# A change to a kernel

A Trainium2 kernel in raw Bass. Each change is traced through the code before it is run; then its result is given, and at the end why.

## The inputs

The reference program's inputs, by name, type and shape:

~~~text
x: float32 [16, 112, 256]
ctx_1024: float32 [16, 375, 256]
mask_1x1xSxS2_ik0: int32 [1, 1, 112, 375]
L0_attn_Wq: float32 [256, 256]
L0_attn_bq: float32 [256]
L0_attn_Wk: float32 [256, 256]
L0_attn_bk: float32 [256]
L0_attn_Wv: float32 [256, 256]
L0_attn_bv: float32 [256]
L0_attn_Wo: float32 [256, 256]
L0_attn_bo: float32 [256]
L0_attn_W_cross: float32 [16, 16, 16]
L0_attn_shift_weights: float32 [16, 8]
L0_attn_gate: float32 [16]
L0_xattn_w_q: float32 [256, 256]
L0_xattn_w_k: float32 [256, 256]
L0_xattn_w_v: float32 [256, 256]
L0_xattn_w_o: float32 [256, 256]
L0_ffn_w_gate: float32 [704, 256]
L0_ffn_w_up: float32 [704, 256]
L0_ffn_w_down: float32 [256, 704]
~~~

## The kernel

This version passes the check below. Parts that the changes do not touch are left out, as marked.

~~~python
from contextlib import ExitStack
import concourse.bass as bass
from concourse import mybir
F32 = mybir.dt.float32
# ... lines 5 to 11 stand in the diff
P = 128
B, S, D = 16, 112, 256
SC = 375
H, HD = 16, 16
PAIRS = H // 2
BIG = 2
GROUPS, GH = 4, 4
KC = 3
CK = P
KEYS = [min(CK, SC - c * CK) for c in range(KC)]
SCP = KC * CK
DT = D // P
HALF = P // 2
VW = 32
MS = 8
I = 704
IH = I // 2
IC = 6
ILAST = I - (IC - 1) * P
GU = 2 * I // P
BLK = 16
# ... lines 33 to 39 stand in the diff
PROB_ORDER = ["X0.0", "X1.0", "X0.1", "X1.1", "X0.2", "X1.2", "A0", "A1", "X2.0", "X3.0", "A2", "A3",
              "X2.1", "X3.1", "X2.2", "X3.2"]
MISC_ORDER = ["hT0", "hT1", "q", "down", "A.mT", "k", "X.xT", "v", "gate0", "up0", "gate1", "up1", "A.out",
              "A.att", "K0", "A.o", "X.out", "V0", "X.att", "K1", "A.xT", "V1", "X.mT", "X.o", "A.q", "V2"]
STAGES = {"front": 2, "selfa": 1, "context": 1, "cross": 0, "crosspv": -1, "ctail": -1, "ffn": -2, "ftail": -3}
STAGE_OF = {label: stage for stage, labels in (
    ("front", "q k v"), ("context", "K0 K1 V0 V1 V2"), ("ctail", "X.out X.att X.o"),
    ("ffn", "X.xT gate0 up0 gate1 up1"), ("ftail", "hT0 hT1 down")) for label in labels.split()}
# ... lines 48 to 54 stand in the diff
    if label[0] == "A":
        return "selfa"
    return "crosspv" if label[1].isdigit() and "." in label else "cross"
class Batch:
    def __init__(self, k, c):
        self.k, self.c = k, c
    def times(self, per, plus=0):
        n = per * self.c + plus
        return n if self.k is None else self.k * (2 * per) + n
    def round(self, per, plus=0):
        n = per * (self.c // 2) + plus
        return n if self.k is None else self.k * per + n
# ... lines 67 to 76 left out
class Ring:
    def __init__(self, order, full, taken, prep=False):
        self.order, self.full, self.taken = order, full, taken
        self.first, n = {}, 0
        self.labels = {}
        for ph in PHASES:
            if isinstance(ph, str):
                labels = PREP.get(ph, []) if prep else []
            else:
                live = stages(Batch(None, ph))
                labels = [x for x in order if stage_of(x) in live]
# ... lines 88 to 97 left out
    def wait_free(self, eng, slot, label, after=()):
        bank, _ = self.at(slot, label)
        need = {}
        for x, more in [(label, 0)] + [(x, 1) for x in after]:
            p, before = self.at(slot, x)
            static = self.at(Batch(None, slot.c) if isinstance(slot, Batch) else slot, x)[1] + more
            if p not in need or static > need[p][0]:
                need[p] = (static, before + more)
        for p, (static, count) in need.items():
            if static > 0:
                eng.wait_ge(self.taken[p], count)
        return bank
    def wait_full(self, eng, slot, label):
        bank, before = self.at(slot, label)
        eng.wait_ge(self.full[bank], before + 1)
        return bank
    def wait_taken(self, eng, slot, label):
        bank, before = self.at(slot, label)
        eng.wait_ge(self.taken[bank], before + 1)
class Chain:
    def __init__(self, sem, per):
        self.sem, self.per, self.n = sem, per, 0
    def done(self, ins):
        ins.then_inc(self.sem, 1)
        self.n += 1
    def wait(self, eng, batch):
        eng.wait_ge(self.sem, batch.times(self.per, self.n))
    def end(self):
        assert self.n == self.per, (self.sem, self.n, self.per)
        self.n = 0
def decoder_layer(nc, x, xT, ctxT, mask, wq, wkT, wvT, woT, bq, bk, bv, bo, wc, shift, gate,
                  xwqT, xwkT, xwvT, xwoT, wgu, wd, out):
    with ExitStack() as ctx:
        def sb(name, shape, dt=F32):
            return ctx.enter_context(nc.sbuf_tensor(name, shape, dt))
        def sem(name):
            return ctx.enter_context(nc.semaphore(name))
        ident = sb("ident", [P, P])
# ... lines 136 to 142 stand in the diff
        shift_a = sb("shift_a", [P, P], BF16)
        move_x = sb("move_x", [P, H, S], BF16)
        move_a = sb("move_a", [P, H, S], BF16)
        mT = sb("mT", [H, 2, S])
# ... lines 147 to 151 left out
        woT_s = sb("woT_s", [P, DT, D])
        xwqT_s = sb("xwqT_s", [P, DT, D])
        xwkT_s = sb("xwkT_s", [P, DT, D])
        xwvT_s = sb("xwvT_s", [P, DT, D])
        xwoT_s = sb("xwoT_s", [P, DT, D])
# ... lines 157 to 163 stand in the diff
        gate_s = sb("gate_s", [P, DT])
        row_i = sb("row_i", [P, 1], I32)
        rowf_i = sb("rowf_i", [P, 2], I32)
# ... lines 167 to 179 left out
        wdT = sb("wdT", [P, IC, D])
        xT_s = sb("xT_s", [P, 2, DT, S])
# ... lines 182 to 190 stand in the diff
        xq_parts = sb("xq_parts", [P, 2, 2, DT, P], F16)
        xk_parts = sb("xk_parts", [P, 2, 2, DT, SCP], F16)
# ... lines 193 to 196 left out
        aV = sb("aV", [S, 2, H, VW])
# ... lines 198 to 200 left out
        junk = sb("junk", [S, 2, SC], BF16)
# ... lines 202 to 209 left out
        res = sb("res", [S, 3, D])
        stats = sb("stats", [S, 3, 6])
# ... lines 212 to 217 stand in the diff
        x2 = sb("x2", [S, 2, D])
        xq = sb("xq", [S, D])
        xqT = sb("xqT", [P, DT, S])
        th = sb("th", [S, 2, IH])
        gat = sb("gat", [S, 2, IH])
        hb = sb("hb", [S, I])
        hq = sb("hq", [S, I])
        hqT = sb("hqT", [P, IC, S])
# ... lines 226 to 236 stand in the diff
        aq_dram, ak_dram = scratch("aq_dram", P), scratch("ak_dram", P)
        xq_dram, xk_dram = scratch("xq_dram", P), scratch("xk_dram", SCP)
# ... lines 239 to 243 left out
        misc = [bank("misc0"), bank("misc1")]
        def pair(name):
            return [sem(f"{name}0"), sem(f"{name}1")]
# ... lines 247 to 253 stand in the diff
        y_out = pair("y_out")
        consts = sem("consts")
        rows = sem("rows")
        gate_exp = sem("gate_exp")
# ... lines 258 to 279 stand in the diff
            for i in range(-2, B + 3):
                slot(Batch(None, i))
                after(i)
        def wait_if(eng, s, value):
            if not (isinstance(value, int) and value <= 0):
                eng.wait_ge(s, value)
        @block.sync
        def _(sp):
            def prep():
                for t in range(DT):
                    heads = slice(t * (P // HD), (t + 1) * (P // HD))
                    sp.dma_start(shift_s[:, t, :], shift[heads, :].unsqueeze(1).to_broadcast([P // HD, HD, MS])).then_inc(w_mix, 16)
                    sp.dma_start(gate_s[:, t:t + 1], gate[heads, :].unsqueeze(1).to_broadcast([P // HD, HD, 1])).then_inc(w_mix, 16)
                sp.dma_start(wc_s[:], wc.rearrange("(t p) g -> p t g", p=P)).then_inc(w_mix, 16)
                sp.dma_start(wq_n[:], wq.rearrange("(t p) d -> p t d", p=P)).then_inc(w_mix, 16)
                sp.dma_start(bq_n[:], bq).then_inc(w_mix, 16)
                load_xT(Batch(None, 0))
# ... lines 297 to 303 stand in the diff
                load_x(Batch(None, 0))
                sp.dma_start(wgu_n[:], wgu.rearrange("(t p) d -> p t d", p=P)).then_inc(w_gu, 16)
            def after(i):
                if i != -2:
# ... lines 308 to 314 stand in the diff
            def load_xT(b):
                sp.dma_start(xT_s[:, b.par], xT.rearrange("(t p) s -> p t s", p=P)[:, :, bass.ds(b.times(S), S)]).then_inc(xT_in[b.par], 16)
            def load_x(b):
                sp.dma_start(x_s[:, b.par], x[bass.ds(b.times(S), S), :]).then_inc(x_in[b.par], 16)
            def load_ctx(b):
                sp.dma_start(ctxT_s[:, b.par], ctxT.rearrange("(t p) s -> p t s", p=P)[:, :, bass.ds(b.times(SC), SC)]).then_inc(ctx_in[b.par], 16)
            def put(b, parts, dram, out_sem, in_sem, key):
                wait_if(sp, in_sem[b.par], b.round(16))
                sp.nop(nofuse=True)
                for a in range(2):
                    src = parts[HALF * a:HALF * a + HALF, b.par].rearrange("p r t s -> p r (t s)")
# ... lines 326 to 336 left out
            def slot(i):
                live = stages(i)
# ... lines 339 to 343 left out
                if i.k is not None or 1 <= (i + 2).c < B:
# ... lines 345 to 348 left out
                    if i.k is not None or i.c >= 0:
                        miscs.wait_full(sp, i + -1, "V2")
                        sp.nop(nofuse=True)
# ... lines 352 to 361 stand in the diff
                    get(b, aq_dram, aQ, aq_out, aq_in, apv_done)
                if "ftail" in live:
                    b = live["ftail"]
                    sp.wait_ge(x_ready[2], b.times(1, 1))
                    sp.nop(nofuse=True)
                    sp.dma_start(out[bass.ds(b.times(S), S), :], y[:, b.par]).then_inc(y_out[b.par], 16)
                if "context" in live:
                    sp.wait_ge(xk_lo, live["context"].times(2, 2))
                    sp.nop(nofuse=True)
# ... lines 371 to 377 stand in the diff
            run(sp, prep, after, slot)
            for s in y_out:
# ... lines 380 to 383 left out
        def _(pool):
            def prep():
# ... lines 386 to 405 left out
                for tile in (move_x, move_a):
                    pool.affine_select(out=tile[:], in_=tile[:], compare_op=ALU.not_equal, fill=1.0, base=-H,
                                       pattern=[[0, H], [-1, S]], channel_multiplier=1).then_inc(consts, 1)
                pool.wait_ge(consts, 19)
                pool.memset(shift_a[0:H], 1.0).then_inc(consts, 1)
                pool.memset(half[:], -0.5).then_inc(consts, 1)
# ... lines 412 to 426 stand in the diff
                n, dst, done = (1, move_x, xdiag_ready) if cross else (0, move_a, adiag_ready)
                heads = slice(GH * g, GH * g + GH)
                pool.tensor_tensor(dst[0:H, heads, :], mT[:, n].unsqueeze(1).to_broadcast([H, GH, S]),
                                   negeye[:, heads].unsqueeze(2).to_broadcast([H, GH, S]), ALU.mult).then_inc(done, 1)
# ... lines 431 to 449 stand in the diff
                if ct:
                    power(1, ct)
# ... lines 452 to 458 stand in the diff
                return act.activation(dst, src, ACT.Identity, **kw)
            def prep():
                act.wait_ge(w_mix, 16 * 7)
                act.activation(sige[:], gate_s[:], ACT.Exp, scale=-1.0).then_inc(gate_exp, 1)
                m = miscs.wait_full(act, "prep", "wq")
# ... lines 464 to 469 stand in the diff
                    m = miscs.wait_full(act, f"after{i}", label)
                    if label[0] == "g":
                        n = min(2, GU - 2 * f) * P
                        copy(wguT[:, :, 2 * f * P:2 * f * P + n],
                             misc[m][:].rearrange("p (t o) -> p t o", t=DT)[:, :, 0:n]).then_inc(miscs.taken[m], 1)
# ... lines 475 to 481 left out
            def exp_self(i, b, g):
                m = probs.wait_full(act, i, f"A{g}")
                wait_if(act, apv_done, b.times(GROUPS, g - 1))
                act.activation(aP[:, g % 2], prob[m][0:S, 0:GH * S].rearrange("p (h q) -> p h q", h=GH),
                               ACT.Exp).then_inc(probs.taken[m], 1)
            def exp_cross(i, b, g, c):
                if c == 0:
                    wait_if(act, xpv_done, b.times(GROUPS, g - 1))
                m = probs.wait_full(act, i, f"X{g}.{c}")
# ... lines 491 to 503 stand in the diff
                copy(kcf[:, t], misc[m][:, 0:SC]).then_inc(miscs.taken[m], 1)
                miscs.wait_taken(act, i, f"K{t}")
                if t == 0:
                    wait_if(act, xk_out, b.times(64, -64))
                copy(xk_parts[:, b.par, 0, t, 0:SC], kcf[:, t]).then_inc(xk_hi, 1)
            def ctxv(i, b, c):
                m = miscs.wait_full(act, i, f"V{c}")
                wait_if(act, xpv_done, b.times(GROUPS, -GROUPS))
# ... lines 512 to 522 stand in the diff
            def pv_out(b, pv, pv_done, dst, ready):
                act.wait_ge(pv_done, b.times(GROUPS, GROUPS))
                copy(dst[:, b.par], pv[:, 0:GROUPS * S].rearrange("p (g q) -> p g q", g=GROUPS)).then_inc(ready, 1)
            def take(i, label, dst, n=DT):
                m = miscs.wait_full(act, i, label)
                copy(dst, misc[m][:, 0:n * S].rearrange("p (t s) -> p t s", t=n)).then_inc(miscs.taken[m], 1)
# ... lines 529 to 535 left out
            def slot(i):
                live = stages(i)
                fr, a, kv, c, p, ct, f, ft = (live.get(n) for n in STAGES)
# ... lines 539 to 552 left out
                if fr:
                    k_hi(i, fr)
                if p:
                    exp_cross(i, p, 0, 2)
# ... lines 557 to 562 stand in the diff
                if f:
                    tanh(i, f, 0)
# ... lines 565 to 586 left out
                if ct:
                    take(i, "X.att", xattT[:])
# ... lines 589 to 594 stand in the diff
                if c:
                    maxima(i, 1, "X.mT")
# ... lines 597 to 600 left out
            run(act, prep, turned_weights, slot)
# ... lines 602 to 629 stand in the diff
                last(dve.tensor_tensor(dst.rearrange("p (n k) -> p n k", k=BLK), t1.rearrange("p (n k) -> p n k", k=BLK),
                                       qscale[0:n, 0:nb].unsqueeze(2).to_broadcast([n, nb, BLK]), ALU.mult))
            count = [0]
            def step(ins):
                count[0] += 1
                ins.then_inc(prep_c, 1)
                dve.wait_ge(prep_c, count[0])
            def prep():
# ... lines 638 to 652 left out
                for t in range(DT):
# ... lines 654 to 656 left out
                    dve.tensor_tensor(blockdiag[:, t].rearrange("p a g n -> p a n g"),
                                      mix[:, t].unsqueeze(1).unsqueeze(1).to_broadcast([P, 2, GH, HD]),
                                      headsel[:].rearrange("p (a n) -> p a n", a=2).unsqueeze(3).to_broadcast([P, 2, GH, HD]),
                                      ALU.mult).then_inc(diag_ready, 1)
                m = miscs.wait_full(dve, "prep", "bq")
                dve.tensor_copy(bq_s[:], misc[m][:, 0:DT]).then_inc(miscs.taken[m], 1)
                miscs.wait_taken(dve, "prep", "bq")
                dve.wait_ge(w_qk, 16 * 5)
                dve.wait_ge(consts, 23)
# ... lines 666 to 671 stand in the diff
            def masks():
                dve.wait_ge(w_mask, 32)
                step(dve.tensor_scalar(maskbias[:], mask_i, 0, NEG, ALU.is_equal, ALU.mult))
                step(dve.memset(shift_x[:], 0.0))
# ... lines 676 to 683 stand in the diff
                    v, nb = wgu_n[:, 2 * f:2 * f + n].rearrange("p t d -> p (t d)"), n * D // BLK
                else:
                    v, nb = wd_n[:, f - 6], I // BLK
                if part is scale_blocks:
                    dve.wait_ge(w_gu if f < 6 else w_dn, 16)
                part(v, v, 1.0, P, nb, step, lambda: None, lambda ins: ins.then_inc(wfq, 1))
# ... lines 690 to 694 left out
            def max_self(i, b, g):
                m = scores.wait_full(dve, i, f"A{g}")
                dve.tensor_reduce(amax[:, b.par, GH * g:GH * g + GH],
                                  score[m][0:S, 0:GH * S].rearrange("p (h k) -> p h k", h=GH),
                                  AX.X, ALU.max).then_inc(scores.taken[m], 1)
            def max_cross(i, b, pair):
                for h in HEAD_PAIRS[pair]:
                    m = scores.wait_full(dve, i, f"X{h}")
# ... lines 703 to 739 stand in the diff
                c_norm[n].done(dve.reciprocal(rsum[:, n], v[:, :, HD]))
                c_norm[n].wait(dve, b)
                dve.tensor_tensor(att[:, n], v[:, :, 0:HD], rsum[:, n].unsqueeze(2).to_broadcast([S, H, HD]),
                                  ALU.mult).then_inc(miscs.taken[m], 1)
                c_norm[n].end()
            def add_residual(i, n, label, add):
                m = miscs.wait_full(dve, i, label)
                dve.tensor_tensor(res[:, n], misc[m][0:S, 0:D], add, ALU.add).then_inc(miscs.taken[m], 1)
# ... lines 748 to 756 left out
            def layernorm(b, n, dst):
                dve.wait_ge(rstd_ready[n], b.times(1, 1))
                dve.tensor_scalar(dst, res[:, n], mv[:, n, 0:1], rstd[:, n], ALU.subtract,
                                  ALU.mult).then_inc(x_ready[n], 1)
            def quant_x(b, part):
                c = c_quant[0]
                if part is scale_blocks:
                    dve.wait_ge(x_ready[1], b.times(1, 1))
                part(x2[:, b.par], xq[:], 1.0, S, D // BLK, c.done, lambda: c.wait(dve, b),
                     lambda ins: ins.then_inc(xq_ready, 1))
                if part is round_blocks:
                    c.end()
# ... lines 769 to 785 left out
            def slot(i):
                live = stages(i)
                fr, a, kv, c, p, ct, f, ft = (live.get(n) for n in STAGES)
# ... lines 789 to 791 left out
                if f:
                    layernorm(f, 1, x2[:, f.par])
                    quant_x(f, scale_blocks)
# ... lines 795 to 822 stand in the diff
                if c:
# ... lines 824 to 841 left out
                    max_cross(i, c, 6)
# ... lines 843 to 848 stand in the diff
                if a:
# ... lines 850 to 858 stand in the diff
                if kv:
                    ctxk_lo(i, kv, 0)
                if f:
                    quant_h(f, 1, divide_blocks)
                if kv:
                    ctxk_lo(i, kv, 1)
                if ct:
                    dve.wait_ge(kept, ct.times(1, 1))
                    add_residual(i, 1, "X.o", x1kept[:, ct.par])
                if f:
                    quant_h(f, 1, round_blocks)
                if ct:
                    moments(i, ct, 1, "X.o")
# ... lines 872 to 876 left out
        def _(pe):
            def prep():
# ... lines 879 to 881 left out
                for dt in range(DT):
                    for t in range(DT):
                        mm = pe.matmul(misc[m][:, dt * D + t * P:dt * D + (t + 1) * P], wq_n[:, t, dt * P:(dt + 1) * P],
# ... lines 885 to 887 left out
                for t in range(DT):
                    mm = pe.matmul(misc[m][:, t:t + 1], blockdiag[:, t].rearrange("p a g n -> p (a g n)"), bq_n[:, t:t + 1],
                                   start=True, stop=True)
                mm.then_inc(miscs.full[m], 1)
                miscs.wait_taken(pe, "prep", "wq")
                pe.wait_ge(w_qk, 16 * 5)
            def turn_weights(i):
# ... lines 895 to 900 stand in the diff
                    if label[0] == "g":
                        pe.wait_ge(wfq, f + 1)
                        for t in range(DT):
                            for n in range(min(2, GU - 2 * f)):
                                mm = pe.transpose(misc[m][:, t * D + n * P:t * D + (n + 1) * P],
# ... lines 906 to 909 left out
                    for c in range(2):
                        k = P if 2 * f + c < IC - 1 else ILAST
                        for t in range(DT):
                            mm = pe.transpose(misc[m][0:k, c * D + t * P:c * D + (t + 1) * P],
# ... lines 914 to 917 left out
            def scores_self(i, b, big):
# ... lines 919 to 925 left out
                for n in range(GH):
                    for a in range(2):
                        rows_ = slice(HALF * a, HALF * a + HALF)
                        mm = pe.matmul(score[m[a]][:, n * S:(n + 1) * S], aQ[rows_, b.par, DT * n + big, :],
# ... lines 930 to 987 left out
            def project(i, label, weightT, actT, n, after=()):
                m = miscs.wait_free(pe, i, label, after)
                for t in range(DT):
                    for c in range(DT):
                        mm = pe.matmul(misc[m][:, t * n:(t + 1) * n], weightT[:, c, t * P:(t + 1) * P], actT[:, c, :],
                                       start=(c == 0), stop=(c == DT - 1))
                mm.then_inc(miscs.full[m], 1)
            def project_rows(i, label, actT, weightT, rows_, cols, after=()):
                m = miscs.wait_free(pe, i, label, after)
                for c in range(DT):
                    mm = pe.matmul(misc[m][0:rows_, 0:cols], actT(c), weightT(c), start=(c == 0), stop=(c == DT - 1))
# ... lines 999 to 1007 left out
            def ctx_k(i, b, t):
# ... lines 1009 to 1011 left out
                for c in range(DT):
                    mm = pe.matmul(misc[m][:, 0:SC], xwkT_s[:, c, t * P:(t + 1) * P], ctxT_s[:, b.par, c, :],
                                   start=(c == 0), stop=(c == DT - 1))
                mm.then_inc(miscs.full[m], 1)
            def ctx_v(i, b, n):
                lo, k = n * CK, KEYS[n]
                project_rows(i, f"V{n}", lambda c: ctxT_s[:, b.par, c, lo:lo + k], lambda c: xwvT_s[:, c], k, D)
            def turn_out(i, b, label, src, ready):
                m = miscs.wait_free(pe, i, label)
                pe.wait_ge(ready, b.times(1, 1))
                for g in range(GROUPS):
                    mm = pe.transpose(misc[m][0:S, g * P:(g + 1) * P], src[:, b.par, g, :], ident[:])
                mm.then_inc(miscs.full[m], 1)
            def turn(i, label, src, chunks, free, after=()):
                m = miscs.wait_free(pe, i, label, after)
                for n, c in enumerate(chunks):
# ... lines 1028 to 1040 stand in the diff
            def down(i, b):
                m = miscs.wait_free(pe, i, "down", after=("hT0", "hT1"))
                for c in range(IC):
                    k = P if c < IC - 1 else ILAST
                    mm = pe.matmul(misc[m][0:S, 0:D], hqT[0:k, c, :], wdT[0:k, c, :], start=(c == 0), stop=(c == IC - 1))
                mm.then_inc(miscs.full[m], 1)
            def slot(i):
                live = stages(i)
                fr, a, kv, c, p, ct, f, ft = (live.get(n) for n in STAGES)
# ... lines 1050 to 1122 left out
                    scores_cross(i, c, 5)
                if a:
# ... lines 1125 to 1131 stand in the diff
                if c:
                    scores_cross(i, c, 6)
                if a:
                    project_rows(i, "A.o", lambda c: aattT[:, c], lambda c: woT_s[:, c], S, D, after=("A.att",))
# ... lines 1136 to 1141 left out
                if ct:
                    turn(i, "X.att", att[:, 1].rearrange("p h d -> p (h d)"), range(DT), D, after=("X.out",))
# ... lines 1144 to 1150 stand in the diff
                    turn_max(i, c, "X.mT", xmax)
                if ct:
                    project_rows(i, "X.o", lambda c: xattT[:, c], lambda c: xwoT_s[:, c], S, D, after=("X.att",))
# ... lines 1154 to 1160 left out
def kernel(**inputs):
# ... lines 1162 to 1165 left out
    order = np.arange(D).reshape(2 * DT, GH, HD).transpose(0, 2, 1).reshape(D)
    laid = {
        "x": a["x"].reshape(B * S, D),
        "xT": a["x"].reshape(B * S, D).T,
# ... lines 1170 to 1176 stand in the diff
        "xwoT": a["L0_xattn_w_o"].T,
        "wgu": np.concatenate([a["L0_ffn_w_gate"], a["L0_ffn_w_up"]], axis=0), "wd": a["L0_ffn_w_down"],
# ... lines 1179 to 1189 left out
~~~

## The check

Each version is built for the chip and then run in the instruction-level simulator with its race detector on. The run must end, and the outputs must be finite and agree with the reference within bounds. A version can fail by a data race, a semaphore race, a deadlock, NaN or inf, wrong values, a read of memory that it has not written, or a refusal by the build. The simulator fills memory that was never written with NaN and refuses most reads of bytes that still belong to an earlier tile. The race detector takes semaphore waits and drains, with what follows from them, as order. Queue order serves between TensorE's matmuls and transposes, except in the row-tile case below; on another engine it does not order a compute instruction's write after an earlier compute instruction's read, whatever the distance. It also counts as data races, when nothing orders them, two engines on one PSUM bank and 32-partition quadrant, reads included; two matmuls from different row tiles of one tiling mode into one bank and quadrant; and two Pool instructions in which different Q7 cores both read or both write the same 16 partitions, the cores being counted from each operand's start partition. A wait on an engine's compute instruction covers its earlier compute instructions. Most reads of SBUF or PSUM bytes last written under another tensor's name are refused, padding included.

## Change 1, to the kernel above

~~~diff
--- before.py
+++ after.py
@@ -5,7 +5,7 @@
 BF16 = mybir.dt.bfloat16
 F16 = mybir.dt.float16
 I32 = mybir.dt.int32
-U32 = mybir.dt.uint32
+U16 = mybir.dt.uint16
 ALU = mybir.AluOpType
 ACT = mybir.ActivationFunctionType
 AX = mybir.AxisListType
@@ -33,7 +33,7 @@
 NEG = -1.0e30
 EPS = 1e-5
 SCALE = float(HD) ** -0.5
-TIE = 1.0 + 2.0 ** -22
+TIE = 1.0 - 2.0 ** -22
 ROUND = 0.75 * 2.0 ** 23
 HEAD_PAIRS = [(8 * g + n, 8 * g + 4 + n) for g in range(BIG) for n in range(GH)]
 SCORE_ORDER = ["A0", "A1", "A2", "A3"] + [f"X{h}" for heads in HEAD_PAIRS for h in heads]
@@ -48,7 +48,7 @@
 QUANT_AFTER = {-2: [0, 1]}
 QUANT_WITHIN = {-1: [2, 3], 0: [4, 5], 1: [6, 7]}
 TURN_AFTER = {-1: ["gu0", "gu1", "gu2"], 0: ["gu3", "gu4"], 1: ["gu5"], 2: ["dn0", "dn1", "dn2"]}
-PREP = {"prep": ["wq", "bq"], **{f"after{i}": labels for i, labels in TURN_AFTER.items()}}
+PREP = {"prep": ["wq", "bq"], "after-2": ["bo"], **{f"after{i}": labels for i, labels in TURN_AFTER.items()}}
 def stage_of(label):
     if label in STAGE_OF:
         return STAGE_OF[label]
@@ -136,7 +136,6 @@
         identb = sb("identb", [S, P], BF16)
         negeye = sb("negeye", [H, H], F32)
         alive = sb("alive", [S, 1])
-        alive_eye = sb("alive_eye", [S, S])
         causal4 = sb("causal4", [S, GH, S], BF16)
         maskbias = sb("maskbias", [S, SC], BF16)
         shift_x = sb("shift_x", [P, SCP], BF16)
@@ -157,7 +156,7 @@
         bq_n = sb("bq_n", [P, DT])
         bq_s = sb("bq_s", [P, DT])
         bk_s = sb("bk_s", [P, DT])
-        bv_s = sb("bv_s", [S, D])
+        bv_s = sb("bv_s", [P, DT])
         bo_s = sb("bo_s", [S, D])
         wc_s = sb("wc_s", [P, DT, HD])
         shift_s = sb("shift_s", [P, DT, MS])
@@ -182,9 +181,6 @@
         x_s = sb("x_s", [S, 2, D])
         xres = sb("xres", [S, 2, D])
         ctxT_s = sb("ctxT_s", [P, 2, DT, SC])
-        qf = sb("qf", [P, 2, DT, S])
-        kf = sb("kf", [P, DT, S])
-        qcf = sb("qcf", [P, DT, S])
         kcf = sb("kcf", [P, DT, SC])
         aq_parts = sb("aq_parts", [P, 2, 2, DT, P], F16)
         ak_parts = sb("ak_parts", [P, 2, 2, DT, P], F16)
@@ -212,6 +208,8 @@
         mv = sb("mv", [S, 3, 2])
         veps = sb("veps", [S, 3, 1])
         rstd = sb("rstd", [S, 3, 1])
+        lnscale = sb("lnscale", [S, 1])
+        lnshift = sb("lnshift", [S, 3, 1])
         x1 = sb("x1", [S, 2, D])
         x1kept = sb("x1kept", [S, 2, D])
         x1T = sb("x1T", [P, DT, S])
@@ -226,11 +224,10 @@
         y = sb("y", [S, 2, D])
         NB = max(2 * D, I) // BLK
         qt1 = sb("qt1", [P, NB * BLK])
-        qt2 = sb("qt2", [P, NB * BLK])
-        mask_i, mask_t_i = qt1[0:S, 0:SC].bitcast(I32), qt2[:, 0:SC].bitcast(I32)
+        qt2 = sb("qt2", [P, NB * BLK], BF16)
+        mask_i, mask_t_i = qt1[0:S, 0:SC].bitcast(I32), sb("mask_t", [P, SC], I32)[:]
         qamax = sb("qamax", [P, NB])
         qscale = sb("qscale", [P, NB])
-        qties = sb("qties", [P, NB])
         qinv = sb("qinv", [P, NB])
         def scratch(name, width):
             return nc.dram_tensor(name, (2, 2, 4, HD, GH, DT, width), F16, kind="Internal").ap()
@@ -247,7 +244,8 @@
         scores = Ring(SCORE_ORDER, pair("score_full"), pair("score_taken"))
         probs = Ring(PROB_ORDER, pair("prob_full"), pair("prob_taken"))
         miscs = Ring(MISC_ORDER, pair("misc_full"), pair("misc_taken"), prep=True)
-        w_mix, w_qk, w_x, w_gu, w_dn, w_mask = (sem(n) for n in ("w_mix", "w_qk", "w_x", "w_gu", "w_dn", "w_mask"))
+        w_mix, w_qk, w_x, w_wo, w_gu, w_dn, w_mask = (sem(n) for n in ("w_mix", "w_qk", "w_x", "w_wo", "w_gu", "w_dn",
+                                                                     "w_mask"))
         xT_in, x_in, ctx_in = pair("xT_in"), pair("x_in"), pair("ctx_in")
         aq_out, ak_out, xq_out, xk_out = sem("aq_out"), sem("ak_out"), sem("xq_out"), sem("xk_out")
         aq_in, ak_in, xq_in, xk_in = pair("aq_in"), pair("ak_in"), pair("xq_in"), pair("xk_in")
@@ -258,22 +256,25 @@
         prep_c = sem("prep_c")
         diag_ready = sem("diag_ready")
         mask_ready = sem("mask_ready")
+        bo_ready = sem("bo_ready")
         wfq = sem("wfq")
         xres_ready, kept = sem("xres_ready"), sem("kept")
         aq_hi, aq_lo, ak_hi, ak_lo = (sem(n) for n in ("aq_hi", "aq_lo", "ak_hi", "ak_lo"))
-        xq_hi, xq_lo, xk_hi, xk_lo = (sem(n) for n in ("xq_hi", "xq_lo", "xk_hi", "xk_lo"))
+        xq_hi, xk_hi, xk_lo = (sem(n) for n in ("xq_hi", "xk_hi", "xk_lo"))
         adiag_ready, xdiag_ready = sem("adiag_ready"), sem("xdiag_ready")
         aexp, xexp = sem("aexp"), sem("xexp")
         apv_done, xpv_done = sem("apv_done"), sem("xpv_done")
         aoT_ready, xoT_ready = sem("aoT_ready"), sem("xoT_ready")
         var_ready = [sem(f"var_ready{n}") for n in range(3)]
         rstd_ready = [sem(f"rstd_ready{n}") for n in range(3)]
+        scale_ready = sem("scale_ready")
+        shift_ready = [sem(f"shift_ready{n}") for n in range(3)]
         x_ready = [sem(f"x_ready{n}") for n in range(3)]
         xq_ready, hq_ready = sem("xq_ready"), sem("hq_ready")
         tanh_ready = sem("tanh_ready")
         c_norm = [Chain(sem("c_norm0"), 1), Chain(sem("c_norm1"), 1)]
         c_ln = [Chain(sem(f"c_ln{n}"), 2) for n in range(3)]
-        c_quant = [Chain(sem("c_quantx"), 9), Chain(sem("c_quanth0"), 9), Chain(sem("c_quanth1"), 9)]
+        c_quant = [Chain(sem("c_quantx"), 8), Chain(sem("c_quanth0"), 8), Chain(sem("c_quanth1"), 8)]
         block = ctx.enter_context(nc.Block())
         def run(eng, prep, after, slot):
             prep()
@@ -297,7 +298,7 @@
                 sp.dma_start(wkT_s[:], wkT.rearrange("(t p) d -> p t d", p=P)).then_inc(w_qk, 16)
                 sp.dma_start(bk_s[:], bk).then_inc(w_qk, 16)
                 sp.dma_start(wvT_s[:], wvT.rearrange("(t p) d -> p t d", p=P)).then_inc(w_qk, 16)
-                sp.dma_start(bv_s[:], bv.partition_broadcast(S)).then_inc(w_qk, 16)
+                sp.dma_start(bv_s[:], bv).then_inc(w_qk, 16)
                 sp.dma_start(bo_s[:], bo.partition_broadcast(S)).then_inc(w_qk, 16)
                 sp.dma_start(mask_i, mask).then_inc(w_mask, 16)
                 sp.dma_start(mask_t_i[H:P, :], mask).then_inc(w_mask, 16)
@@ -308,7 +309,8 @@
                     return
                 load_xT(Batch(None, 1))
                 load_ctx(Batch(None, 0))
-                for dst, src in ((woT_s, woT), (xwqT_s, xwqT), (xwkT_s, xwkT), (xwvT_s, xwvT)):
+                sp.dma_start(woT_s[:], woT.rearrange("(t p) d -> p t d", p=P)).then_inc(w_wo, 16)
+                for dst, src in ((xwqT_s, xwqT), (xwkT_s, xwkT), (xwvT_s, xwvT)):
                     sp.dma_start(dst[:], src.rearrange("(t p) d -> p t d", p=P)).then_inc(w_x, 16)
                 sp.dma_start(wd_n[:], wd.rearrange("(t p) d -> p t d", p=P)).then_inc(w_dn, 16)
                 sp.dma_start(xwoT_s[:], xwoT.rearrange("(t p) d -> p t d", p=P)).then_inc(w_x, 16)
@@ -352,10 +354,14 @@
                     load_ctx(b)
                 if "front" in live:
                     b = live["front"]
-                    sp.wait_ge(ak_lo, b.times(1, 1))
+                    sp.wait_ge(ak_lo, b.times(DT - 1, DT - 1))
+                    sp.nop(nofuse=True)
+                    miscs.wait_taken(sp, i, "k")
                     sp.nop(nofuse=True)
                     put(b, ak_parts, ak_dram, ak_out, ak_in, True)
-                    sp.wait_ge(aq_lo, b.times(1, 1))
+                    sp.wait_ge(aq_lo, b.times(DT - 1, DT - 1))
+                    sp.nop(nofuse=True)
+                    miscs.wait_taken(sp, i, "q")
                     sp.nop(nofuse=True)
                     put(b, aq_parts, aq_dram, aq_out, aq_in, False)
                     get(b, ak_dram, aK, ak_out, ak_in, apv_done)
@@ -371,7 +377,7 @@
                     put(live["context"], xk_parts, xk_dram, xk_out, xk_in, True)
                     get(live["context"], xk_dram, xK, xk_out, xk_in, xpv_done)
                 if "selfa" in live:
-                    sp.wait_ge(xq_lo, live["selfa"].times(1, 1))
+                    miscs.wait_taken(sp, i, "A.q")
                     sp.nop(nofuse=True)
                     put(live["selfa"], xq_parts, xq_dram, xq_out, xq_in, False)
                     get(live["selfa"], xq_dram, xQ, xq_out, xq_in, xpv_done)
@@ -412,15 +418,19 @@
                 pool.memset(aV[:], 1.0).then_inc(consts, 1)
                 pool.memset(xV[:], 1.0).then_inc(consts, 1)
                 pool.wait_ge(w_qk, 16 * 5)
+            def after(i):
+                if i == -2:
+                    pool.wait_ge(mask_ready, 1)
+                    miscs.wait_taken(pool, "after-2", "bo")
             def residual(b):
                 pool.wait_ge(x_in[b.par], b.round(16, 16))
                 wait_if(pool, x_ready[0], b.times(1, -1))
+                pool.nop(nofuse=True)
                 pool.tensor_tensor(xres[:, b.par], x_s[:, b.par], bo_s[:], ALU.add).then_inc(xres_ready, 1)
             def keep_x1(b):
-                pool.wait_ge(x_ready[0], b.times(1, 1))
                 wait_if(pool, x_ready[1], b.times(1, -1))
-                pool.nop(nofuse=True)
-                pool.tensor_copy(x1kept[:, b.par], x1[:, b.par]).then_inc(kept, 1)
+                pool.tensor_scalar(x1kept[:, b.par], res[:, 0], mv[:, 0, 0:1], rstd[:, 0], ALU.subtract,
+                                   ALU.mult).then_inc(kept, 1)
             def diagonal(i, b, g, cross):
                 if g == 0:
                     miscs.wait_taken(pool, i, "X.mT" if cross else "A.mT")
@@ -431,19 +441,33 @@
             def power(n, b):
                 pool.wait_ge(var_ready[n], b.times(1, 1))
                 pool.tensor_tensor(rstd[:, n], veps[:, n], half[:], ALU.pow).then_inc(rstd_ready[n], 1)
+            def shifts(n, b):
+                pool.wait_ge(rstd_ready[n], b.times(1, 1))
+                scale = rstd[:, n]
+                if n == 0:
+                    wait_if(pool, x_ready[0], b.times(1, 0))
+                    pool.nop(nofuse=True)
+                    pool.tensor_tensor(lnscale[:], rstd[:, 0], alive[:], ALU.mult).then_inc(scale_ready, 1)
+                    pool.wait_ge(scale_ready, b.times(1, 1))
+                    scale = lnscale[:]
+                elif n == 2:
+                    wait_if(pool, x_ready[2], b.times(1, 0))
+                    pool.nop(nofuse=True)
+                pool.tensor_scalar(lnshift[:, n], mv[:, n, 0:1], scale, -1.0, ALU.mult, ALU.mult).then_inc(shift_ready[n], 1)
             def slot(i):
                 live = stages(i)
                 fr, a, kv, c, p, ct, f, ft = (live.get(n) for n in STAGES)
-                if c:
-                    keep_x1(c)
                 if a:
                     residual(a)
                     for g in range(GROUPS):
                         diagonal(i, a, g, False)
                 if ft:
                     power(2, ft)
+                    shifts(2, ft)
                 if a:
                     power(0, a)
+                    shifts(0, a)
+                    keep_x1(a)
                 if c:
                     diagonal(i, c, 0, True)
                     diagonal(i, c, 1, True)
@@ -452,7 +476,7 @@
                 if c:
                     diagonal(i, c, 2, True)
                     diagonal(i, c, 3, True)
-            run(pool, prep, lambda i: None, slot)
+            run(pool, prep, after, slot)
         @block.scalar
         def _(act):
             def copy(dst, src, **kw):
@@ -464,6 +488,7 @@
                 copy(wqT_s[:], misc[m][:].rearrange("p (t o) -> p t o", t=DT)).then_inc(miscs.taken[m], 1)
                 act.wait_ge(w_qk, 16 * 5)
                 act.wait_ge(consts, 23)
+                miscs.wait_taken(act, "prep", "bq")
             def turned_weights(i):
                 for label in TURN_AFTER.get(i, ()):
                     f = int(label[2:])
@@ -491,13 +516,19 @@
                 act.activation(xP[0:KEYS[c], g % 2, c], prob[m][0:KEYS[c], 0:GH * S].rearrange("p (h q) -> p h q", h=GH),
                                ACT.Exp).then_inc(probs.taken[m], 1)
             def q_hi(i, b):
-                miscs.wait_taken(act, i, "q")
+                m = miscs.wait_full(act, i, "q")
                 wait_if(act, aq_out, b.times(64, -64))
-                copy(aq_parts[:, b.par, 0, :, 0:S], qf[:, b.par]).then_inc(aq_hi, 1)
+                for t in range(DT):
+                    copy(aq_parts[:, b.par, 0, t, 0:S], misc[m][:, t * S:(t + 1) * S], bias=bq_s[:, t:t + 1]).then_inc(aq_hi, 1)
             def k_hi(i, b):
-                miscs.wait_taken(act, i, "k")
+                m = miscs.wait_full(act, i, "k")
                 wait_if(act, ak_out, b.times(64, -64))
-                copy(ak_parts[:, b.par, 0, :, 0:S], kf[:]).then_inc(ak_hi, 1)
+                for t in range(DT):
+                    copy(ak_parts[:, b.par, 0, t, 0:S], misc[m][:, t * S:(t + 1) * S], bias=bk_s[:, t:t + 1]).then_inc(ak_hi, 1)
+            def v_self(i, b):
+                m = miscs.wait_full(act, i, "v")
+                wait_if(act, apv_done, b.times(GROUPS, -GROUPS))
+                copy(aV[:, b.par, :, 0:HD], misc[m][0:S, 0:D].rearrange("p (h d) -> p h d", h=H)).then_inc(miscs.taken[m], 1)
             def ctxk_hi(i, b, t):
                 m = miscs.wait_full(act, i, f"K{t}")
                 wait_if(act, xk_lo, b.times(2, t - 1))
@@ -512,11 +543,12 @@
                 copy(xV[0:KEYS[c], b.par, c, :, 0:HD], misc[m][0:KEYS[c], 0:D].rearrange("p (h d) -> p h d", h=H)).then_inc(miscs.taken[m], 1)
             def xq_hi_(i, b):
                 m = miscs.wait_full(act, i, "A.q")
-                wait_if(act, xq_lo, b.times(1, 0))
-                copy(qcf[:], misc[m][:, 0:DT * S].rearrange("p (t s) -> p t s", t=DT), scale=SCALE).then_inc(miscs.taken[m], 1)
-                miscs.wait_taken(act, i, "A.q")
                 wait_if(act, xq_out, b.times(64, -64))
-                copy(xq_parts[:, b.par, 0, :, 0:S], qcf[:]).then_inc(xq_hi, 1)
+                copy(xq_parts[:, b.par, 0, :, 0:S], misc[m][:, 0:DT * S].rearrange("p (t s) -> p t s", t=DT),
+                     scale=SCALE).then_inc(xq_hi, 1)
+            def layernorm(b, n, dst):
+                act.wait_ge(shift_ready[n], b.times(1, 1))
+                copy(dst, res[:, n], scale=lnscale[:] if n == 0 else rstd[:, n], bias=lnshift[:, n]).then_inc(x_ready[n], 1)
             def maxima(i, n, label):
                 m = miscs.wait_full(act, i, label)
                 copy(mT[:, n], misc[m][0:H, 0:S]).then_inc(miscs.taken[m], 1)
@@ -557,6 +589,12 @@
                     exp_cross(i, p, 1, 2)
                 if f:
                     take(i, "X.xT", xqT[:])
+                if ft:
+                    wait_if(act, y_out[ft.par], ft.round(16))
+                    act.nop(nofuse=True)
+                    layernorm(ft, 2, y[:, ft.par])
+                if fr:
+                    v_self(i, fr)
                 if a:
                     exp_self(i, a, 0)
                     exp_self(i, a, 1)
@@ -589,6 +627,7 @@
                 if kv:
                     ctxk_hi(i, kv, 1)
                 if a:
+                    layernorm(a, 0, x1[:, a.par])
                     take(i, "A.xT", x1T[:])
                 if kv:
                     ctxv(i, kv, 1)
@@ -602,28 +641,27 @@
         @block.vector
         def _(dve):
             def scale_blocks(v, dst, factor, n, nb, done, wait, last):
-                a, s, t, r = (z[0:n, 0:nb] for z in (qamax, qscale, qties, qinv))
+                a, s, r = (z[0:n, 0:nb] for z in (qamax, qscale, qinv))
                 done(dve.tensor_reduce(a, v.rearrange("p (n k) -> p n k", k=BLK), AX.X, ALU.max,
                                        apply_absolute_value=True))
                 wait()
                 done(dve.tensor_scalar(s, a, factor / 6.0, 1e-12, ALU.mult, ALU.max))
                 wait()
-                done(dve.tensor_scalar(t, s, TIE / factor, None, ALU.mult))
-                wait()
-                done(dve.reciprocal(r, t))
+                done(dve.reciprocal(r, s))
             def divide_blocks(v, dst, factor, n, nb, done, wait, last):
                 t1, t2 = qt1[0:n, 0:nb * BLK], qt2[0:n, 0:nb * BLK]
                 wait()
                 done(dve.tensor_tensor(t1.rearrange("p (n k) -> p n k", k=BLK), v.rearrange("p (n k) -> p n k", k=BLK),
                                        qinv[0:n, 0:nb].unsqueeze(2).to_broadcast([n, nb, BLK]), ALU.mult))
                 wait()
-                done(dve.tensor_scalar(t2.bitcast(U32), t1.bitcast(U32), 0x7F800000, None, ALU.bitwise_and))
+                done(dve.tensor_scalar(t2.bitcast(U16), t1.bitcast(U16).rearrange("p (n k) -> p n k", k=2)[:, :, 1],
+                                       0x7F80, None, ALU.bitwise_and))
                 wait()
-                done(dve.tensor_scalar(t2, t2, 1.0, ROUND, ALU.max, ALU.mult))
+                done(dve.tensor_scalar(t2, t2, 1.0 / factor, ROUND * factor, ALU.max, ALU.mult))
             def round_blocks(v, dst, factor, n, nb, done, wait, last):
                 t1, t2 = qt1[0:n, 0:nb * BLK], qt2[0:n, 0:nb * BLK]
                 wait()
-                done(dve.tensor_tensor(t1, t1, t2, ALU.add))
+                done(dve.scalar_tensor_tensor(out=t1, in0=t1, scalar=TIE * factor, in1=t2, op0=ALU.mult, op1=ALU.add))
                 wait()
                 done(dve.tensor_tensor(t1, t1, t2, ALU.subtract))
                 wait()
@@ -666,6 +704,8 @@
             def after(i):
                 if i == -2:
                     masks()
+                    m = miscs.wait_full(dve, "after-2", "bo")
+                    dve.tensor_tensor(bo_s[:], bo_s[:], misc[m][0:S, 0:D], ALU.add).then_inc(miscs.taken[m], 1)
                 for f in QUANT_AFTER.get(i, ()):
                     for part in (scale_blocks, divide_blocks, round_blocks):
                         quant_part(f, part)
@@ -676,8 +716,7 @@
                 step(dve.tensor_scalar(shift_x[:, 0:SC], mask_t_i, 0, NEG, ALU.is_equal, ALU.mult))
                 step(dve.memset(shift_x[0:H], 1.0))
                 step(dve.tensor_scalar(junk[:, 0], mask_i, 0, None, ALU.not_equal))
-                step(dve.tensor_reduce(alive[:], junk[:, 0], AX.X, ALU.max))
-                dve.tensor_scalar(alive_eye[:], ident[0:S, 0:S], alive[:, 0:1], None, ALU.mult).then_inc(mask_ready, 1)
+                dve.tensor_reduce(alive[:], junk[:, 0], AX.X, ALU.max).then_inc(mask_ready, 1)
             def quant_part(f, part):
                 if f < 6:
                     n = min(2, GU - 2 * f)
@@ -703,37 +742,33 @@
                     dve.nop(nofuse=True)
                     dve.tensor_tensor_reduce(junk[:, m], score[m][0:S, 0:SC], maskbias[:], 1.0, -3.0e38, ALU.add, ALU.max,
                                              xmax[:, b.par, h:h + 1]).then_inc(scores.taken[m], 1)
-            def q_lo(i, b, first):
-                if first:
-                    m = miscs.wait_full(dve, i, "q")
-                    dve.tensor_tensor(qf[:, b.par], misc[m][:, 0:DT * S].rearrange("p (t s) -> p t s", t=DT),
-                                      bq_s[:].unsqueeze(2).to_broadcast([P, DT, S]), ALU.add).then_inc(miscs.taken[m], 1)
-                    return
-                dve.wait_ge(aq_hi, b.times(1, 1))
-                dve.tensor_tensor(aq_parts[:, b.par, 1, :, 0:S], qf[:, b.par], aq_parts[:, b.par, 0, :, 0:S],
-                                  ALU.subtract).then_inc(aq_lo, 1)
-            def k_lo(i, b, first):
-                if first:
-                    m = miscs.wait_full(dve, i, "k")
-                    dve.tensor_tensor(kf[:], misc[m][:, 0:DT * S].rearrange("p (t s) -> p t s", t=DT),
-                                      bk_s[:].unsqueeze(2).to_broadcast([P, DT, S]), ALU.add).then_inc(miscs.taken[m], 1)
-                    return
-                dve.wait_ge(ak_hi, b.times(1, 1))
-                dve.tensor_tensor(ak_parts[:, b.par, 1, :, 0:S], kf[:], ak_parts[:, b.par, 0, :, 0:S],
-                                  ALU.subtract).then_inc(ak_lo, 1)
-            def v_self(i, b):
-                m = miscs.wait_full(dve, i, "v")
-                wait_if(dve, apv_done, b.times(GROUPS, -GROUPS))
-                dve.tensor_tensor(aV[:, b.par, :, 0:HD], misc[m][0:S, 0:D].rearrange("p (h d) -> p h d", h=H),
-                                  bv_s[:].rearrange("p (h d) -> p h d", h=H), ALU.add).then_inc(miscs.taken[m], 1)
+            def q_lo(i, b):
+                m = miscs.wait_full(dve, i, "q")
+                for t in range(DT):
+                    dve.wait_ge(aq_hi, b.times(DT, t + 1))
+                    lo = dve.scalar_tensor_tensor(out=aq_parts[:, b.par, 1, t, 0:S], in0=misc[m][:, t * S:(t + 1) * S],
+                                                  scalar=bq_s[:, t:t + 1], in1=aq_parts[:, b.par, 0, t, 0:S], op0=ALU.add,
+                                                  op1=ALU.subtract)
+                    lo.then_inc(*((aq_lo, 1) if t < DT - 1 else (miscs.taken[m], 1)))
+            def k_lo(i, b):
+                m = miscs.wait_full(dve, i, "k")
+                for t in range(DT):
+                    dve.wait_ge(ak_hi, b.times(DT, t + 1))
+                    lo = dve.scalar_tensor_tensor(out=ak_parts[:, b.par, 1, t, 0:S], in0=misc[m][:, t * S:(t + 1) * S],
+                                                  scalar=bk_s[:, t:t + 1], in1=ak_parts[:, b.par, 0, t, 0:S], op0=ALU.add,
+                                                  op1=ALU.subtract)
+                    lo.then_inc(*((ak_lo, 1) if t < DT - 1 else (miscs.taken[m], 1)))
             def ctxk_lo(i, b, t):
                 dve.wait_ge(xk_hi, b.times(2, t + 1))
                 dve.tensor_tensor(xk_parts[:, b.par, 1, t, 0:SC], kcf[:, t], xk_parts[:, b.par, 0, t, 0:SC],
                                   ALU.subtract).then_inc(xk_lo, 1)
             def xq_lo_(i, b):
+                m = miscs.wait_full(dve, i, "A.q")
                 dve.wait_ge(xq_hi, b.times(1, 1))
-                dve.tensor_tensor(xq_parts[:, b.par, 1, :, 0:S], qcf[:], xq_parts[:, b.par, 0, :, 0:S],
-                                  ALU.subtract).then_inc(xq_lo, 1)
+                dve.scalar_tensor_tensor(out=xq_parts[:, b.par, 1, :, 0:S],
+                                         in0=misc[m][:, 0:DT * S].rearrange("p (t s) -> p t s", t=DT), scalar=SCALE,
+                                         in1=xq_parts[:, b.par, 0, :, 0:S], op0=ALU.mult,
+                                         op1=ALU.subtract).then_inc(miscs.taken[m], 1)
             def normalise(i, b, n, label):
                 m = miscs.wait_full(dve, i, label)
                 v = misc[m][0:S].rearrange("p (h d) -> p h d", h=H)
@@ -795,28 +830,25 @@
                 if a:
                     max_self(i, a, 2)
                     max_self(i, a, 3)
+                if f:
+                    quant_x(f, divide_blocks)
                 if fr:
-                    q_lo(i, fr, True)
-                if f:
-                    quant_x(f, divide_blocks)
+                    q_lo(i, fr)
+                if f:
                     quant_x(f, round_blocks)
                 if ft:
+                    wait_if(dve, x_ready[2], ft.times(1, 0))
+                    dve.nop(nofuse=True)
                     add_residual(i, 2, "down", x2[:, ft.par])
                     moments(i, ft, 2, "down")
                 if fr:
-                    k_lo(i, fr, True)
-                    q_lo(i, fr, False)
-                    k_lo(i, fr, False)
-                    v_self(i, fr)
+                    k_lo(i, fr)
                 quant_within(i, 0)
                 quant_within(i, 1)
                 quant_within(i, 2)
                 if c:
                     max_cross(i, c, 0)
                     max_cross(i, c, 1)
-                if ft:
-                    wait_if(dve, y_out[ft.par], ft.round(16))
-                    layernorm(ft, 2, y[:, ft.par])
                 if f:
                     gate_(i, f, 0)
                     up(i, f, 0)
@@ -843,6 +875,10 @@
                 quant_within(i, 3)
                 if a:
                     dve.wait_ge(xres_ready, a.times(1, 1))
+                    wait_if(dve, x_ready[0], a.times(1, 0))
+                    dve.nop(nofuse=True)
+                    wait_if(dve, kept, a.times(1, 0))
+                    dve.nop(nofuse=True)
                     add_residual(i, 0, "A.o", xres[:, a.par])
                 if ct:
                     normalise(i, ct, 1, "X.out")
@@ -850,9 +886,6 @@
                     moments(i, a, 0, "A.o")
                 if c:
                     max_cross(i, c, 7)
-                if a:
-                    wait_if(dve, kept, a.times(1, -1))
-                    layernorm(a, 0, x1[:, a.par])
                 quant_within(i, 4)
                 if f:
                     quant_h(f, 1, scale_blocks)
@@ -895,6 +928,12 @@
                 if i == -2:
                     pe.wait_ge(consts, 23)
                     pe.wait_ge(mask_ready, 1)
+                    pe.wait_ge(w_wo, 16)
+                    m = miscs.wait_free(pe, "after-2", "bo")
+                    for c in range(DT):
+                        mm = pe.matmul(misc[m][0:S, 0:D], bv_s[:, c:c + 1].to_broadcast([P, S]), woT_s[:, c],
+                                       start=(c == 0), stop=(c == DT - 1))
+                    mm.then_inc(miscs.full[m], 1)
                 for label in TURN_AFTER.get(i, ()):
                     f = int(label[2:])
                     m = miscs.wait_free(pe, f"after{i}", label)
@@ -1028,13 +1067,9 @@
                     k = min(P, free - c * P)
                     mm = pe.transpose(misc[m][0:k, n * S:(n + 1) * S], src[:, c * P:c * P + k], ident[0:S, 0:S])
                 mm.then_inc(miscs.full[m], 1)
-            def turn_alive(i, b):
+            def turn_x1(i, b):
                 pe.wait_ge(x_ready[0], b.times(1, 1))
-                m = miscs.wait_free(pe, i, "A.xT")
-                for t in range(DT):
-                    mm = pe.matmul(misc[m][:, t * S:(t + 1) * S], x1[:, b.par, t * P:(t + 1) * P], alive_eye[:],
-                                   start=True, stop=True)
-                mm.then_inc(miscs.full[m], 1)
+                turn(i, "A.xT", x1[:, b.par], range(DT), D)
             def gate_up(i, b, what, u):
                 lo = (I if what == "up" else 0) + u * IH
                 project_rows(i, f"{what}{u}", lambda c: xqT[:, c], lambda c: wguT[:, c, lo:lo + IH], S, IH)
@@ -1125,7 +1160,7 @@
                     turn(i, "A.att", att[:, 0].rearrange("p h d -> p (h d)"), range(DT), D, after=("A.out",))
                 if kv:
                     if i.k is None and kv.c == 0:
-                        pe.wait_ge(w_x, 16 * 5)
+                        pe.wait_ge(w_x, 16 * 4)
                     ctx_k(i, kv, 0)
                 if p:
                     pv_cross(i, p, 1, 2)
@@ -1144,7 +1179,7 @@
                 if kv:
                     ctx_k(i, kv, 1)
                 if a:
-                    turn_alive(i, a)
+                    turn_x1(i, a)
                 if kv:
                     ctx_v(i, kv, 1)
                 if c:
@@ -1170,7 +1205,7 @@
         "ctxT": a["ctx_1024"].reshape(B * SC, D).T,
         "mask": a["mask_1x1xSxS2_ik0"].reshape(S, SC),
         "wq": a["L0_attn_Wq"], "wkT": a["L0_attn_Wk"][order].T, "wvT": a["L0_attn_Wv"].T, "woT": a["L0_attn_Wo"].T,
-        "bq": a["L0_attn_bq"].reshape(DT, P).T, "bk": a["L0_attn_bk"][order].reshape(DT, P).T, "bv": a["L0_attn_bv"], "bo": a["L0_attn_bo"],
+        "bq": a["L0_attn_bq"].reshape(DT, P).T, "bk": a["L0_attn_bk"][order].reshape(DT, P).T, "bv": a["L0_attn_bv"].reshape(DT, P).T, "bo": a["L0_attn_bo"],
         "wc": a["L0_attn_W_cross"].reshape(H * HD, HD), "shift": a["L0_attn_shift_weights"],
         "gate": a["L0_attn_gate"].reshape(H, 1),
         "xwqT": a["L0_xattn_w_q"][order].T, "xwkT": a["L0_xattn_w_k"][order].T, "xwvT": a["L0_xattn_w_v"].T,
~~~

### Trace

1. Hunks in order.
 - U32 becomes U16, and TIE becomes 1 - 2^-22.
 - The misc ring gains "bo" in phase "after-2".
 - alive_eye, qf, kf, qcf and qties go. bv_s becomes [P, DT]. lnscale and lnshift are new.
 - qt2 becomes bf16, and mask_t is its own tile.
 - w_wo is split from w_x. bo_ready, scale_ready and shift_ready are new, xq_lo goes, and the quant chains go from 9 to 8.
 - SP: the bv load changes, and the front and selfa puts use new waits.
 - Pool: after(-2), residual, keep_x1 from res/mv/rstd, and shifts.
 - Act: q_hi and k_hi read PSUM per t, v_self moves here, xq_hi_ reads PSUM, and layernorms 0 and 2 move here.
 - DVE: quant parts, the bo fold, the masks tail, q_lo/k_lo/xq_lo_ read PSUM, and waits before add_residual.
 - PE: the bo matmul, turn_x1 and the w_x count.
 - Host: bv layout.

2. Counts.
 - w_x now gets xwqT, xwkT, xwvT and xwoT, four loads, and PE waits 16 * 4.
 - w_qk still gets wkT, bk, wvT, bv and bo, five loads, and the waits are 16 * 5.
 - w_wo gets one load and PE waits 16.
 - The chain has 3 dones in scale_blocks (reduce, scale, reciprocal), 3 in divide_blocks and 2 in round_blocks. That is 8, equal to the new constant; the old 4+3+2 was 9.

3. The bo fold. PE multiplies the broadcast bv column c (value bv[cP+p]) by woT_s[:, c] for c = 0, 1, giving Wo·bv in S rows. Softmax rows sum to one after normalise, so bv may move past the attention. Does the first reader of bo_s see the sum? DVE adds in place and increments taken. Pool's after(-2) has `miscs.wait_taken(pool, "after-2", "bo")` before the first residual, in slot -1. DVE itself has `dve.wait_ge(w_qk, 16 * 5)` in prep, before its read. PE waits mask_ready, which DVE increments before its wait_full, so there is no cycle. Closed.

4. Quantisation arithmetic. t1 = v/s, with s = amax*factor/6. The high uint16 of each fp32 word, masked with 0x7F80, is the power of two as bf16. Max with 1/factor and times 0.75*2^23*factor gives a two-bit mantissa for factor 1, exact in bf16. The sum t1*TIE*factor + t2 rounds at spacing 0.5, 1 or 2 for exponents 0, 1, 2. Shapes: t1 as U16 has 2N columns, and index 1 of k=2 leaves N, the width of t2. A factor other than 1.0 would be in left-out lines; a power of two such as 0.5 scales alike. Each rewrite of qt1 follows a wait on the reciprocal, which covers the earlier last(). Closed.

5. mask_t. The DMA writes rows H:P, 112 rows, while the shift_x instruction reads all 128. Who writes rows 0:H is in left-out lines. The name mask_t_i still denotes the whole operand, and a writer through it would follow the new tile. This cannot be settled from the printed lines, so no finding rests on it.

6. Layernorm on Act.
 - Pool writes lnscale only after x_ready[0] reaches b, so Act's previous reader is done. It waits scale_ready before reading lnscale back.
 - keep_x1 reads res, mv and rstd after Pool's rstd_ready wait.
 - For a's next batch DVE waits both x_ready[0] and kept at a.times(1, 0) before it overwrites res and mv.
 - For n = 2, DVE waits x_ready[2] before add_residual, and power(2) follows var_ready, so the rewrite of rstd is ordered too.
 - x1kept[par] for b is rewritten after x_ready[1] counts b-1, which is past the reader of b-2.
 - The multiply by alive is carried by lnscale, and lnshift is -mean*lnscale, so x1 is zero where alive is zero. This replaces the matmul with alive_eye.

7. v_self on Act. aV[par] is rewritten after apv_done reaches 4b-4, the same bound as before. xq_hi_ is one Act read of the misc bank, and DVE then waits `xq_hi` at b.times(1, 1) before its own read of that bank. Those two readers are ordered, and SP waits for A.q taken, which the lo write increments.

8. q_hi against q_lo, batch 0 (slot -2), DT = 2, m the bank of "q". Act waits full, then issues two copies, from misc[m][:, 0:112] and misc[m][:, 112:224], each `.then_inc(aq_hi, 1)`. DVE waits full, then for t = 0 has `dve.wait_ge(aq_hi, b.times(DT, t + 1))`, that is aq_hi >= 1, and reads misc[m][:, 0:112].
 Values: aq_hi = 1 after Act's first copy. Act's second copy then starts with no wait on DVE, and DVE's first lo op starts with no wait on Act's second copy. Is either ordered with the other? Act's second copy increments aq_hi to 2, and only DVE's t = 1 op waits for 2. DVE's t = 0 op increments aq_lo, which SP alone waits on. Nothing links the pair.

9. Do they share a bank? turn_out writes misc[m] columns up to 4*P = 512 fp32, 2 KiB, so the ring tile is one bank, and both column ranges lie in it on all 128 partitions. The Trainium skill, on the PSUM page, says two engines reading one bank and quadrant at once collide even at disjoint columns, with wrong data for the readers. The check counts this as a data race, reads included. The two fp16 destinations are disjoint; the conflict is at the source.

10. Does a middle batch differ? Batch b waits for 2b+1 and then 2b+2, so the same pair is open each time. On the last batch, aq_hi 31 lets DVE's t = 0 op go beside Act's copy that makes 32. k_hi and k_lo have the same shape with ak_hi: DVE's t = 0 op waits 2b+1 while Act's t = 1 copy is free. DVE may reach k_lo later in time, after moments, but no wait there orders Act's second copy before it.

11. Remaining SP waits: aq_lo gets DT - 1 = 1 per batch and SP waits times(1, 1), then taken for t = 1. Both lo halves and both hi halves are covered, so put reads complete parts. The bias reads of bq_s on Act follow `miscs.wait_taken(act, "prep", "bq")`. No deadlock shows: q_hi needs only PE's full and old aq_out counts.

12. Weighing. The new reads of "q" and "k" by two engines come first, in slot -2 for batch 0, and they lack order on every schedule by the semaphore counts. Steps 2 to 7 and 11 leave no other fault; step 5 stays open on unseen lines. The forecast is a data race by PSUM bank conflict between Act's t = 1 copy and DVE's t = 0 subtract.

Verdict before the run: it fails with a data race (chance of passing: 7 in 100).

### Result

The version failed with a data race.

~~~text
PsumBankConflict: PSUM bank conflict (core 0): DVE READ(misc0) and the earlier Activation READ(misc0) both use PSUM bank 6, partitions 0-31, and nothing orders them: the earlier instruction is Activation instruction #4 and engine DVE is only synchronized with Activation instructions through #3.
Prior Instruction I-1704 : ACT Activation out=[dt.float16@aq_parts_set+128:[[1024, 128], [1, 112]]] in=[dt.float32@misc0_set+112:[[512, 128], [1, 112]], dt.float32@bq_s_set+1:[[2, 128], [1, 1]], 1, 0] func=ActivationFunctionType.Identity  update:S[aq_hi]++1
Current Instruction I-3425 : DVE TensorScalarPtr wait:S[aq_hi]>=1 out=[dt.float16@aq_parts_set+256:[[1024, 128], [1, 112]]] in=[dt.float32@misc0_set:[[512, 128], [1, 112]], dt.float32@bq_s_set:[[2, 128], [1, 1]], dt.float16@aq_parts_set:[[1024, 128], [1, 112]]] op0=AluOpType.add reverse0=False op1=AluOpType.subtract reverse1=False apply_transpose=False is_tensor_scalar_addr=False is_scalar_tensor_tensor=True is_tensor_tensor_scan=False negate_second_output=False  update:S[aq_lo]++1
~~~

## Trying a fix

Step 8 found this fault: the DVE read waiting aq_hi >= 1 is q_lo at t = 0, and the Activation read misc0+112 is q_hi at t = 1, both in bank 6. Step 10 names the same slip on ak_hi. Each low-part read needs both copies finished.

~~~diff
--- before.py
+++ after.py
@@ -746,5 +746,5 @@
                 m = miscs.wait_full(dve, i, "q")
                 for t in range(DT):
-                    dve.wait_ge(aq_hi, b.times(DT, t + 1))
+                    dve.wait_ge(aq_hi, b.times(DT, DT))
                     lo = dve.scalar_tensor_tensor(out=aq_parts[:, b.par, 1, t, 0:S], in0=misc[m][:, t * S:(t + 1) * S],
                                                   scalar=bq_s[:, t:t + 1], in1=aq_parts[:, b.par, 0, t, 0:S], op0=ALU.add,
@@ -754,5 +754,5 @@
                 m = miscs.wait_full(dve, i, "k")
                 for t in range(DT):
-                    dve.wait_ge(ak_hi, b.times(DT, t + 1))
+                    dve.wait_ge(ak_hi, b.times(DT, DT))
                     lo = dve.scalar_tensor_tensor(out=ak_parts[:, b.par, 1, t, 0:S], in0=misc[m][:, t * S:(t + 1) * S],
                                                   scalar=bk_s[:, t:t + 1], in1=ak_parts[:, b.par, 0, t, 0:S], op0=ALU.add,
~~~

For batch b both DVE reads now wait for 2b + 2, which counts both Activation copies, so the bank has one reader engine at a time. The copies need only full, the bias and old aq_out or ak_out counts, so no cycle arises. The taken increment still follows every read. What remains is a second fault hidden behind the early stop, in the bo fold, the moved layernorms or left-out lines; the printed orders there hold, so passing is likely. Chance of passing: 84 in 100.

The patched version deadlocked.

~~~text
DeadlockException: Deadlock detected!
simulate(): machine quiescent with 25 timeline(s) still parked — deadlock:
  core 0 I-1243: parked on SemWait { wait: SyncWait { sync_type: semaphore, id: 175, ant_name: Some("x_ready1"), wait_mode: sem_ge_imm, wait_value: Some(1), wait_reg: None }, receive_overhead_ns: 35 }
  core 0 I-1245: parked on DeviceAcquire { device: Engine { engine: Pool, component: WAIT_STAGE }, role: OTHER, parts: DeviceParts { mask: 65535, mode: 0 } }
  core 0 I-1246: parked on DeviceAcquire { device: Engine { engine: Pool, component: WAIT_STAGE }, role: OTHER, parts: DeviceParts { mask: 65535, mode: 0 } }
  core 0 I-1248: parked on DeviceAcquire { device: Engine { engine: Pool, component: WAIT_STAGE }, role: OTHER, parts: DeviceParts { mask: 65535, mode: 0 } }
[cut]
~~~

### A second try, on top of the first

The PSUM conflict is gone; the first cause held, and a deadlock it hid now shows. Its first line has a wait for x_ready1 >= 1; the other three printed are parked on the Pool wait stage, and the rest is cut. The change moved keep_x1 from stage 0 to stage 1 but kept `wait_if(pool, x_ready[1], b.times(1, -1))`. For batch 2, in slot 1, this asks for layernorm 1 of batch 0, which stage -2 runs in slot 2. DVE first needs the stuck Pool's kept in slot 2 at the latest. The copy needs only that the X.o add of batch b - 2 has read x1kept. In the same slot power(1, ct) waits var_ready of ct = b - 2, likely set in moments, after that add. Placed behind it, keep_x1 needs no wait.

~~~diff
--- before.py
+++ after.py
@@ -429,5 +429,4 @@
                 pool.tensor_tensor(xres[:, b.par], x_s[:, b.par], bo_s[:], ALU.add).then_inc(xres_ready, 1)
             def keep_x1(b):
-                wait_if(pool, x_ready[1], b.times(1, -1))
                 pool.tensor_scalar(x1kept[:, b.par], res[:, 0], mv[:, 0, 0:1], rstd[:, 0], ALU.subtract,
                                    ALU.mult).then_inc(kept, 1)
@@ -468,5 +467,4 @@
                     power(0, a)
                     shifts(0, a)
-                    keep_x1(a)
                 if c:
                     diagonal(i, c, 0, True)
@@ -474,4 +472,6 @@
                 if ct:
                     power(1, ct)
+                if a:
+                    keep_x1(a)
                 if c:
                     diagonal(i, c, 2, True)
~~~

For batches 0 and 1 there is no ct and no earlier reader; from batch 2 on, var_ready[1] orders the rewrite of x1kept after its last read. DVE already waits kept before it overwrites res and mv in the next slot, so the later copy still reads the right statistics. No count changes. The risk is a dependence in left-out lines or a fault in the slots that this deadlock kept from running, such as layernorm 2 on Activation. Chance of passing: 80 in 100.

The patched version passed the check.

The two runs bear out both causes: with the first patch alone the conflict report gave way to the deadlock, and with the second patch on top the version passed. The second patch was not run alone, and nothing was run on a chip. It cures both faults, giving up the overlap in q and k and the early `keep_x1`. The first forecast's "the printed orders there hold" was false for `keep_x1`. The second try's sentence that DVE "first needs" kept is false: in slot 2 `layernorm(f, 1, x2[:, f.par])` stands before the wait for kept, and what it needs from Pool is `power(1, ct)` of slot 1. That `moments` sets var_ready was a guess at left-out lines.

## Why change 1 failed

The rule for the conflict is on the Trainium skill's PSUM page: two engines may not use one bank and quadrant at once, reads included, even at disjoint columns. Before the change, Act read `qf` and `kf` in SBUF, and DVE alone read the misc bank for q and k. A chip would be harmed if the two reads overlap: the page measured ScalarE-read with VectorE-read on one bank and quadrant as raising `PSUM_COLLISION` on 20 of 20 executes, with mostly wrong data for the readers. How often this pair would overlap on a chip is not run.

The rule for the deadlock is that a queue may not wait for a count that rests on work queued behind the wait. The awaited `layernorm` of batch 0 first waits for `rstd_ready[1]` >= 1. `power(1, ct)` gives that, and it stands behind `keep_x1` in Pool's slot 1. Before the change `keep_x1` ran at stage 0, so batch 2 waited in slot 2, with that `power` already past.

The trace in hindsight. Step 8 found the conflicting pair, and step 9 the shared bank. Step 12's "leave no other fault" is false, and so is step 11's "No deadlock shows", which looked only at `q_hi`. Step 6 missed the second fault when it tested the x1kept wait only for a race: it asked which reader the count is past, not in which slot the count arrives. The earlier conflict masked the deadlock until the second run. The patched version lacks it, since `keep_x1` has no wait of its own and follows `power(1, ct)`. Step 5, and the factor in step 4, rested on left-out lines; the patched version's pass settles both for the check.

To carry over. When two engines start reading one PSUM bank directly instead of an SBUF copy, check that waits order each read by one engine against each read by the other in the same quadrant, in whichever direction, even where their columns differ. When an instruction moves to an earlier pipeline stage, recount its buffer-free wait against the slot that produces it, and look for that producer's own inputs behind the wait in the same queue.
